# A change to a kernel

A Trainium2 kernel in Tile for eight cores. Each change is traced through the code before it is run; then its result is given, and at the end why.

## The reference

~~~python
import numpy as np
import jax
import jax.numpy as jnp
def _softmax(x, axis=-1):
    return jax.nn.softmax(x, axis=axis)
def _gelu(x):
    return jax.nn.gelu(x, approximate=True)
def _silu(x):
    return jax.nn.silu(x)
def _sigmoid(x):
    return jax.nn.sigmoid(x)
def _layernorm(x, axis=-1, eps=1e-05):
    m = jnp.mean(x, axis=axis, keepdims=True)
    v = jnp.var(x, axis=axis, keepdims=True)
    return (x - m) / jnp.sqrt(v + eps)
def _scatter_add(tgt, idx, src, axis=0):
    return tgt.at[idx].add(src)
def _segment_sum(src, seg, n):
    return jax.ops.segment_sum(src, seg, n)
kernel_name = 'mk_adj_resnorm_d2_adj_r2_8fed75'
def setup_float32(seed: int=0):
    np.random.seed(seed)
    _w = jnp.asarray
    def _rec_inputs():
        import jax
        import jax.numpy as jnp
        _gk = jax.random.key(0)
        x = -0.0005207 + 1.001 * jax.random.normal(jax.random.fold_in(_gk, 1), (8192, 128), jnp.float32)
        _a = jax.random.bernoulli(jax.random.fold_in(_gk, 2), 0.000976562, (8192, 8192))
        _a = jnp.logical_or(_a, jnp.eye(8192, dtype=bool))
        _af = _a.astype(jnp.float32)
        _af = _af * jax.random.uniform(jax.random.fold_in(_gk, 3), (8192, 8192), jnp.float32, 0.05, 1)
        adj = _af
        return (x, adj)
    x, adj = _rec_inputs()
    def _L0_gnn_setup():
        import jax, jax.numpy as jnp
        import numpy as np
        IN_DIM = 128
        OUT_DIM = 128
        N = 8192
        key = jax.random.key(0)
        k_x, k_adj, k_w, k_b = jax.random.split(key, 4)
        x = jax.random.normal(k_x, (N, IN_DIM), dtype=jnp.float32)
        adj = jax.random.uniform(k_adj, (N, N), dtype=jnp.float32)
        bound = 1.0 / np.sqrt(2 * IN_DIM)
        W = jax.random.uniform(k_w, (OUT_DIM, 2 * IN_DIM), dtype=jnp.float32, minval=-bound, maxval=bound)
        b = jax.random.uniform(k_b, (OUT_DIM,), dtype=jnp.float32, minval=-bound, maxval=bound)
        return {'x': x, 'adj': adj, 'W': W, 'b': b}
    _L0_gnn_all = _L0_gnn_setup()
    _L0_gnn_in = {k: v for k, v in _L0_gnn_all.items() if k in ('W', 'b')}
    del _L0_gnn_all
    def _L1_gnn_setup():
        import jax, jax.numpy as jnp
        import numpy as np
        ALPHA = 0.1
        N, F = (8192, 128)
        key = jax.random.key(0)
        k1, k2, k3 = jax.random.split(key, 3)
        x = jax.random.normal(k1, (N, F), dtype=jnp.float32)
        adj = jax.random.uniform(k2, (N, N), dtype=jnp.float32)
        h = jax.random.normal(k3, (N, F), dtype=jnp.float32)
        return {'x': x, 'adj': adj, 'h': h}
    _L1_gnn_all = _L1_gnn_setup()
    _L1_gnn_in = {k: v for k, v in _L1_gnn_all.items() if k in ('h',)}
    del _L1_gnn_all
    return {'x': x, 'adj': adj, 'L0_gnn_W': _L0_gnn_in['W'], 'L0_gnn_b': _L0_gnn_in['b'], 'L1_gnn_h': _L1_gnn_in['h']}
def reference_float32(x, adj, L0_gnn_W, L0_gnn_b, L1_gnn_h):
    import jax
    import jax.numpy as jnp
    def _L0_gnn_ref(x, adj, W, b):
        import jax, jax.numpy as jnp
        import numpy as np
        IN_DIM = 128
        OUT_DIM = 128
        N = 8192
        h_N = jnp.matmul(adj, x)
        h_cat = jnp.concatenate([x, h_N], axis=-1)
        out = jnp.maximum(jnp.einsum('nd,od->no', h_cat, W) + b, 0.0)
        return out
    def _L1_gnn_ref(x, adj, h):
        import jax, jax.numpy as jnp
        import numpy as np
        ALPHA = 0.1
        N, F = (8192, 128)
        return (1.0 - ALPHA) * (adj @ x) + ALPHA * h
    x = _layernorm(x + _L0_gnn_ref(x, adj, L0_gnn_W, L0_gnn_b), axis=-1)
    x = _layernorm(x + _L1_gnn_ref(x, adj, L1_gnn_h), axis=-1)
    return x
_drawn_inputs = setup_float32
def setup_float32(seed=0):
    import zlib
    import numpy as np
    out = dict(_drawn_inputs(seed))
    spreads = {}
    factors = {}
    for name, (base, spread) in spreads.items():
        noise = np.random.default_rng([zlib.crc32(name.encode()), seed]).standard_normal(out[name].shape)
        drawn = base * np.exp(spread * noise) if base else spread * noise
        out[name] = jnp.asarray(drawn.astype(out[name].dtype))
    for name, factor in factors.items():
        out[name] = (out[name] * factor).astype(out[name].dtype)
    return out
def setup_inputs():
    return {k: jnp.asarray(v).astype(jnp.bfloat16) for k, v in setup_float32(0).items()}
def reference(**inputs):
    out = reference_float32(**{k: v.astype(jnp.float32) for k, v in inputs.items()})
    return jax.tree.map(lambda v: v.astype(jnp.bfloat16), out)
~~~

## The kernel

This version passes the check below.

~~~python
from collections import deque
from contextlib import ExitStack
from concourse import bass, mybir
from concourse.masks import make_identity
FP = mybir.dt.float32
BF = mybir.dt.bfloat16
ALU = mybir.AluOpType
ACT = mybir.ActivationFunctionType
ENG = mybir.EngineType
GROUPS = [list(range(8))]
EPS = 1e-5
FINAL = ((0, 0), (0, 1), (2, 0), (2, 1))
NCH = 4
L1_PER_PIECE = 6
PREFETCH = 4
X1_LAG = 4
def input_shard_spec():
    return {
        "adj": (("core_a", "core_b", "hbm"), None),
        "L1_gnn_h": (("core_a", "core_b", "hbm"), None),
    }
def kernel(tc, ins, outs):
    nc = tc.nc
    x, adj, W, b, h = (ins[k] for k in ("x", "adj", "L0_gnn_W", "L0_gnn_b", "L1_gnn_h"))
    out = outs[0]
    pid = nc.sync.partition_id()
    with (
        tc.sbuf_pool(name="const", bufs=1) as cpool,
        tc.sbuf_pool(name="wk", bufs=2) as wk,
        tc.psum_pool(name="pacc", bufs=1) as pacc,
        tc.manual_schedule(engines={ENG.PE, ENG.DVE, ENG.Activation, ENG.SP, ENG.Pool}),
    ):
        idb = cpool.tile([128, 128], BF, name="idb")
        make_identity(nc, idb[:])
        ones = cpool.tile([1, 128], BF, name="ones")
        nc.gpsimd.memset(ones[:], 1.0)
        epst = cpool.tile([128, 1], FP, name="epst")
        nc.gpsimd.memset(epst[:], EPS)
        warm = cpool.tile([128, 1], FP, name="warm")
        nc.scalar.activation(warm[:], epst[:], ACT.Sqrt, bias=epst[:])
        wsb = cpool.tile([128, 256], BF, name="wsb")
        bsb = cpool.tile([1, 128], BF, name="bsb")
        xown = cpool.tile([128, 8, 128], BF, name="xown")
        hsb = cpool.tile([128, 8, 128], BF, name="hsb")
        wT = cpool.tile([128, 2, 128], BF, name="wT")
        xT = cpool.tile([128, 8, 128], BF, name="xT")
        adjT = [cpool.tile([128, 32, 256], FP, name=f"adjT{c}") for c in range(NCH)]
        x1all = [cpool.tile([128, 8, 2, 128], BF, name=f"x1all{c}") for c in range(NCH)]
        x1t = cpool.tile([128, 8, 128], FP, name="x1t")
        adjv = adj[:, :].rearrange("(c v q) (r g m) -> g q r c v m", c=32, v=8, g=4, m=256)
        xv = x[:, :].rearrange("(r p k) d -> p r (k d)", r=8, k=8)
        def slots(t, q):
            return t[:].rearrange("p (h k) d -> p k h d", h=2)[:, q]
        def evac(ps, name, scale):
            t = wk.tile([128, 2, 32, 4], BF, name=name)
            nc.scalar.mul(t[:], ps[:].rearrange("p (v2 h c) -> p h c v2", h=2, c=32), scale)
            return t[:].rearrange("p h c v -> p h (c v)")
        def ln_stats(y, n=2):
            st = wk.tile([128, n, 6], FP, name="st")
            mv = wk.tile([128, n, 2], FP, name="mv")
            rs = wk.tile([128, n, 1], FP, name="rs")
            for k in range(n):
                nc.vector.bn_stats(st[:, k, :], y[:, k, :])
            for k in range(n):
                nc.vector.bn_aggr(mv[:, k, :], st[:, k, :])
            nc.scalar.activation(rs[:], mv[:, :, 1:2], ACT.Sqrt, bias=epst[:])
            return mv, rs
        def ln_norm(y, mv, rs, dst, n=2):
            nc.vector.reciprocal(rs[:], rs[:])
            for k in range(n):
                nc.vector.tensor_scalar(dst[:, k, :], y[:, k, :], mv[:, k, 0:1], rs[:, k, 0:1],
                                        ALU.subtract, ALU.mult)
        acc = [pacc.tile([128, 256], FP, name=f"acc{c}") for c in range(NCH)]
        def mov(c, r, k):
            return adjT[c][:, r * 4 + k // 2, :].bitcast(BF).rearrange("p (i e) -> p e i", e=2)[:, k % 2, :]
        l1q = deque()
        def l1_unit(rc, kc):
            for r in range(8):
                for hh in range(2):
                    l1q.append((rc, kc, r, hh))
        def l1_run(n):
            while n and l1q:
                rc, kc, r, hh = l1q.popleft()
                nc.tensor.matmul(acc[rc][:], lhsT=x1all[kc][:, r, hh, :], rhs=mov(rc, r, kc + 4 * hh),
                                 start=(kc == 0 and r == 0 and hh == 0),
                                 stop=(kc == NCH - 2 and r == 7 and hh == 1))
                n -= 1
        st8 = {}
        def send(cc, i, every, mine):
            dst = every[:].rearrange("p r k d -> p r (k d)")
            inc = cc.remote_dma_broadcast_einops(dst, mine[:].rearrange("p k d -> p (k d)"),
                                                 remote_sem=cc.sems[i], repeat="R p f -> S p R f")
            cc.wait_inc(cc.sems[i], inc, acquire=[dst])
        def epi_w(c, hT):
            wp = pacc.tile([128, 2, 128], FP, name="wp", tag="misc", bufs=2)
            for hh in range(2):
                nc.tensor.matmul(wp[:, hh, :], lhsT=xT[:, c + 4 * hh, :], rhs=wT[:, 0, :], start=True, stop=False)
                nc.tensor.matmul(wp[:, hh, :], lhsT=ones[:], rhs=bsb[:], start=False, stop=False)
                nc.tensor.matmul(wp[:, hh, :], lhsT=hT[:, hh, :], rhs=wT[:, 1, :], start=False, stop=True)
            st8["wp"] = wp
        def epi_a(c):
            y = wk.tile([128, 2, 128], FP, name="y")
            nc.vector.scalar_tensor_tensor(y[:], st8["wp"][:], 0.0, slots(xown, c), ALU.max, ALU.add)
            st8["ln"] = (y, *ln_stats(y))
        def epi_b(c):
            x1 = wk.tile([128, 2, 128], BF, name="x1")
            ln_norm(*st8["ln"], x1)
            send(st8["cc"], c, x1all[c], x1)
            nc.gpsimd.tensor_add(slots(x1t, c), slots(x1t, c), x1[:])
        with (
            tc.sbuf_pool(name="xp", bufs=1) as xpool,
            tc.sbuf_pool(name="nat", bufs=6) as npool,
            tc.collective(replica_groups=GROUPS, shared_outs=[t[:] for t in x1all], sems=NCH) as cc,
        ):
            st8["cc"] = cc
            nats = deque()
            def load(n):
                if n >= 8 * NCH:
                    return
                c, r = n // 8, n % 8
                if c == 0:
                    nc.sync.dma_start(out=xall[:, r].rearrange("p k d -> p (k d)"), in_=xv[:, r, :])
                nt = npool.tile([128, 8, 256], BF, name="nat")
                for g in range(4):
                    (nc.gpsimd if g == 3 else nc.sync).dma_start(out=nt[32 * g:32 * g + 32], in_=adjv[g, c, r])
                nats.append(nt)
                if n == 3:
                    nc.sync.dma_start(out=wsb[:], in_=W[:, :])
                    nc.sync.dma_start(out=bsb[:], in_=b[:].unsqueeze(0))
                    nc.sync.dma_start(
                        out=xown[:].rearrange("p k d -> p (k d)"),
                        in_=x[bass.ds(pid * 1024, 1024), :].rearrange("(p k) d -> p (k d)", k=8))
                if n == 7:
                    nc.sync.dma_start(out=hsb[:].rearrange("p k d -> p (k d)"),
                                      in_=h[:, :].rearrange("(p k) d -> p (k d)", k=8))
            xall = xpool.tile([128, 8, 8, 128], BF, name="xall")
            for n in range(PREFETCH):
                load(n)
            for c in range(NCH):
                hps = pacc.tile([128, 256], FP, name="hps", tag="hps", bufs=2)
                for r in range(8):
                    load(c * 8 + r + PREFETCH)
                    nt = nats.popleft()
                    nc.vector.transpose(
                        adjT[c][:, r * 4:r * 4 + 4, :].rearrange("p s (v t) -> p v s t", t=32),
                        nt[:].bitcast(FP).rearrange("p v (t s) -> p v s t", s=4))
                    for k in range(8):
                        nc.tensor.matmul(hps[:], lhsT=xall[:, r, k, :], rhs=mov(c, r, k),
                                         start=(r == 0 and k == 0), stop=(r == 7 and k == 7))
                    if c == 0 and r == 4:
                        pw = pacc.tile([128, 4, 128], BF, name="pw", tag="misc", bufs=2)
                        for k in range(2):
                            nc.tensor.transpose(pw[:, k, :], wsb[:, k * 128:(k + 1) * 128], idb[:])
                        nc.scalar.copy(wT[:], pw[:, 0:2, :])
                        for gg in range(2):
                            px = pacc.tile([128, 4, 128], BF, name="px", tag="misc", bufs=2)
                            for k in range(4):
                                nc.tensor.transpose(px[:, k, :], xown[:, gg * 4 + k, :], idb[:])
                            nc.scalar.copy(xT[:, gg * 4:(gg + 1) * 4, :], px[:])
                    if c == 0 and r == 7:
                        nc.gpsimd.tensor_scalar(x1t[:], hsb[:], 0.1, None, ALU.mult)
                    if c > 0:
                        if r == 0:
                            epi_a(c - 1)
                            for kc in range(c - 1):
                                l1_unit(c - 1, kc)
                        if r == 1:
                            epi_b(c - 1)
                        if r == X1_LAG:
                            for rc in range(c):
                                l1_unit(rc, c - 1)
                        l1_run(L1_PER_PIECE)
                    if r == 7:
                        st8["hps"] = hps
                        hT = evac(hps, "hT", 1.0)
                        l1_run(4)
                        epi_w(c, hT)
            epi_a(NCH - 1)
            epi_b(NCH - 1)
            for kc in range(NCH - 1):
                l1_unit(NCH - 1, kc)
            l1_run(10000)
        with ExitStack() as ostack, tc.sbuf_pool(name="og", bufs=1) as opool:
            ov = out[:, :].rearrange("(r p k) d -> p r (k d)", r=8, k=8)
            kc = NCH - 1
            ogs = [opool.tile([128, 8, 2, 128], BF, name=f"og{gi}") for gi in range(len(FINAL))]
            cc = ostack.enter_context(tc.collective(replica_groups=GROUPS, shared_outs=[t[:] for t in ogs], sems=len(FINAL)))
            for gi, (q, hf) in enumerate(FINAL):
                oT = wk.tile([128, 2, 32, 4], BF, name="oT")
                for j in range(2):
                    rc = q + j
                    a = acc[rc][:].rearrange("p (v2 h c) -> p h v2 c", h=2, c=32)[:, hf]
                    for r in range(8):
                        for hh in range(2):
                            k = kc + 4 * hh
                            mv = adjT[rc][:, r * 4 + k // 2, :].bitcast(BF).rearrange(
                                "p (v2 h c e) -> p e h v2 c", h=2, c=32, e=2)[:, k % 2, hf]
                            nc.tensor.matmul(a, lhsT=x1all[kc][:, r, hh, :], rhs=mv,
                                             start=False, stop=True, skip_group_check=True)
                    nc.scalar.mul(oT[:, j], a.rearrange("p v c -> p c v"), 0.9)
                op = pacc.tile([128, 2, 128], BF, name="op", tag="misc", bufs=2)
                for j in range(2):
                    nc.tensor.transpose(op[:, j, :], oT[:, j].rearrange("p c v -> p (c v)"), idb[:])
                y = wk.tile([128, 2, 128], FP, name="y")
                k0 = q + 4 * hf
                nc.vector.tensor_add(y[:], op[:], x1t[:, k0:k0 + 2, :])
                mv, rs = ln_stats(y)
                o = wk.tile([128, 2, 128], BF, name="o")
                ln_norm(y, mv, rs, o)
                og = ogs[gi]
                send(cc, gi, og, o)
                nc.sync.dma_start(out=ov[:, :, k0 * 128:(k0 + 2) * 128], in_=og[:].rearrange("p r k d -> p r (k d)"))
~~~

## The check

Each version is built for the chip and then run in the instruction-level simulator with its race detector on. The run must end, and the outputs must be finite and agree with the reference within bounds. A version can fail by a data race, a semaphore race, a deadlock, NaN or inf, wrong values, a read of memory that it has not written, or a refusal by the build. The simulator fills memory that was never written with NaN and refuses most reads of bytes that still belong to an earlier tile. Tile gives a tile its slot at its first write; tiles of one tag take their slots in the order in which the code first writes them, while other ready work may be reordered; a deadlock over slots is found when the kernel is built. The race detector takes semaphore waits and drains, with what follows from them, as order. Queue order serves between TensorE's matmuls and transposes, except in the row-tile case below; on another engine it does not order a compute instruction's write after an earlier compute instruction's read, whatever the distance. It also counts as data races, when nothing orders them, two engines on one PSUM bank and 32-partition quadrant, reads included; two matmuls from different row tiles of one tiling mode into one bank and quadrant; and two Pool instructions in which different Q7 cores both read or both write the same 16 partitions, the cores being counted from each operand's start partition. A wait on an engine's compute instruction covers its earlier compute instructions. Most reads of SBUF or PSUM bytes last written under another tensor's name are refused, padding included.

## Change 1, to the kernel above

~~~diff
--- before.py
+++ after.py
@@ -9,21 +9,25 @@
 ENG = mybir.EngineType
 GROUPS = [list(range(8))]
 EPS = 1e-5
-FINAL = ((0, 0), (0, 1), (2, 0), (2, 1))
-NCH = 4
-L1_PER_PIECE = 6
+NQ = 8
+GR = ((0, 1), (2, 3), (4, 5), (6,), (7,))
+GOF = {q: (g, i) for g, qs in enumerate(GR) for i, q in enumerate(qs)}
+L1_PER_PIECE = 8
 PREFETCH = 4
-X1_LAG = 4
+X1_LAG = 5
+FILL = 12
 def input_shard_spec():
     return {
-        "adj": (("core_a", "core_b", "hbm"), None),
-        "L1_gnn_h": (("core_a", "core_b", "hbm"), None),
+        "adj": (("core_a", "core_b"), None),
+        "L1_gnn_h": (("core_a", "core_b"), None),
     }
 def kernel(tc, ins, outs):
     nc = tc.nc
     x, adj, W, b, h = (ins[k] for k in ("x", "adj", "L0_gnn_W", "L0_gnn_b", "L1_gnn_h"))
     out = outs[0]
     pid = nc.sync.partition_id()
+    blk = pid // 2
+    half = pid % 2
     with (
         tc.sbuf_pool(name="const", bufs=1) as cpool,
         tc.sbuf_pool(name="wk", bufs=2) as wk,
@@ -44,46 +48,46 @@
         hsb = cpool.tile([128, 8, 128], BF, name="hsb")
         wT = cpool.tile([128, 2, 128], BF, name="wT")
         xT = cpool.tile([128, 8, 128], BF, name="xT")
-        adjT = [cpool.tile([128, 32, 256], FP, name=f"adjT{c}") for c in range(NCH)]
-        x1all = [cpool.tile([128, 8, 2, 128], BF, name=f"x1all{c}") for c in range(NCH)]
+        adjT = [cpool.tile([128, 32, 128], FP, name=f"adjT{q}") for q in range(NQ)]
+        x1all = [cpool.tile([128, 8, len(qs), 128], BF, name=f"x1all{g}") for g, qs in enumerate(GR)]
         x1t = cpool.tile([128, 8, 128], FP, name="x1t")
-        adjv = adj[:, :].rearrange("(c v q) (r g m) -> g q r c v m", c=32, v=8, g=4, m=256)
-        xv = x[:, :].rearrange("(r p k) d -> p r (k d)", r=8, k=8)
-        def slots(t, q):
-            return t[:].rearrange("p (h k) d -> p k h d", h=2)[:, q]
-        def evac(ps, name, scale):
-            t = wk.tile([128, 2, 32, 4], BF, name=name)
-            nc.scalar.mul(t[:], ps[:].rearrange("p (v2 h c) -> p h c v2", h=2, c=32), scale)
-            return t[:].rearrange("p h c v -> p h (c v)")
-        def ln_stats(y, n=2):
-            st = wk.tile([128, n, 6], FP, name="st")
-            mv = wk.tile([128, n, 2], FP, name="mv")
-            rs = wk.tile([128, n, 1], FP, name="rs")
+        adjv = adj[:, :].rearrange("(p b k) (a g m) -> b k a g p m", p=128, b=2, a=4, g=4)
+        xv = x[:, :].rearrange("(a p k) d -> a p k d", a=4, k=16)
+        hv = h[:, :].rearrange("(p b k) d -> b p k d", b=2, k=8)
+        def ln_stats(y, n):
+            st = wk.tile([128, n, 6], FP, name=f"st{n}")
+            mv = wk.tile([128, n, 2], FP, name=f"mv{n}")
+            rs = wk.tile([128, n, 1], FP, name=f"rs{n}")
             for k in range(n):
                 nc.vector.bn_stats(st[:, k, :], y[:, k, :])
             for k in range(n):
                 nc.vector.bn_aggr(mv[:, k, :], st[:, k, :])
             nc.scalar.activation(rs[:], mv[:, :, 1:2], ACT.Sqrt, bias=epst[:])
             return mv, rs
-        def ln_norm(y, mv, rs, dst, n=2):
+        def ln_norm(y, mv, rs, dst, n):
             nc.vector.reciprocal(rs[:], rs[:])
             for k in range(n):
                 nc.vector.tensor_scalar(dst[:, k, :], y[:, k, :], mv[:, k, 0:1], rs[:, k, 0:1],
                                         ALU.subtract, ALU.mult)
-        acc = [pacc.tile([128, 256], FP, name=f"acc{c}") for c in range(NCH)]
-        def mov(c, r, k):
-            return adjT[c][:, r * 4 + k // 2, :].bitcast(BF).rearrange("p (i e) -> p e i", e=2)[:, k % 2, :]
+        acc = [pacc.tile([128, 4, 128], FP, name=f"acc{i}") for i in range(2)]
+        def blockT(q, a, kk):
+            return adjT[q][:, a * 8 + kk // 2, :].bitcast(BF).rearrange("p (i e) -> p e i", e=2)[:, kk % 2, :]
         l1q = deque()
-        def l1_unit(rc, kc):
-            for r in range(8):
-                for hh in range(2):
-                    l1q.append((rc, kc, r, hh))
+        todo = [(rc, kc) for rc in range(NQ) for kc in range(NQ)]
+        started, loaded, known = set(), set(), set()
+        def l1_more():
+            for u in list(todo):
+                if u[0] in loaded and u[1] in known:
+                    todo.remove(u)
+                    l1q.extend((*u, r) for r in range(8))
         def l1_run(n):
             while n and l1q:
-                rc, kc, r, hh = l1q.popleft()
-                nc.tensor.matmul(acc[rc][:], lhsT=x1all[kc][:, r, hh, :], rhs=mov(rc, r, kc + 4 * hh),
-                                 start=(kc == 0 and r == 0 and hh == 0),
-                                 stop=(kc == NCH - 2 and r == 7 and hh == 1))
+                rc, kc, r = l1q.popleft()
+                g, i = GOF[kc]
+                nc.tensor.matmul(acc[rc // 4][:, rc % 4, :], lhsT=blockT(rc, r // 2, 8 * (r % 2) + kc),
+                                 rhs=x1all[g][:, r, i, :], start=rc not in started,
+                                 stop=(kc == NQ - 1 and r == 7), skip_group_check=True)
+                started.add(rc)
                 n -= 1
         st8 = {}
         def send(cc, i, every, mine):
@@ -91,122 +95,129 @@
             inc = cc.remote_dma_broadcast_einops(dst, mine[:].rearrange("p k d -> p (k d)"),
                                                  remote_sem=cc.sems[i], repeat="R p f -> S p R f")
             cc.wait_inc(cc.sems[i], inc, acquire=[dst])
-        def epi_w(c, hT):
-            wp = pacc.tile([128, 2, 128], FP, name="wp", tag="misc", bufs=2)
-            for hh in range(2):
-                nc.tensor.matmul(wp[:, hh, :], lhsT=xT[:, c + 4 * hh, :], rhs=wT[:, 0, :], start=True, stop=False)
-                nc.tensor.matmul(wp[:, hh, :], lhsT=ones[:], rhs=bsb[:], start=False, stop=False)
-                nc.tensor.matmul(wp[:, hh, :], lhsT=hT[:, hh, :], rhs=wT[:, 1, :], start=False, stop=True)
-            st8["wp"] = wp
-        def epi_a(c):
-            y = wk.tile([128, 2, 128], FP, name="y")
-            nc.vector.scalar_tensor_tensor(y[:], st8["wp"][:], 0.0, slots(xown, c), ALU.max, ALU.add)
-            st8["ln"] = (y, *ln_stats(y))
-        def epi_b(c):
-            x1 = wk.tile([128, 2, 128], BF, name="x1")
-            ln_norm(*st8["ln"], x1)
-            send(st8["cc"], c, x1all[c], x1)
-            nc.gpsimd.tensor_add(slots(x1t, c), slots(x1t, c), x1[:])
+        def epi_w(q, hT):
+            g, i = GOF[q]
+            if i == 0:
+                st8["wp"] = pacc.tile([128, 2, 128], FP, name="wp", tag="misc", bufs=2)
+            wp = st8["wp"]
+            nc.tensor.matmul(wp[:, i, :], lhsT=xT[:, q, :], rhs=wT[:, 0, :], start=True, stop=False)
+            nc.tensor.matmul(wp[:, i, :], lhsT=ones[:], rhs=bsb[:], start=False, stop=False)
+            nc.tensor.matmul(wp[:, i, :], lhsT=hT[:], rhs=wT[:, 1, :], start=False, stop=True)
+        def epi_a(g):
+            qs = GR[g]
+            n = len(qs)
+            y = wk.tile([128, n, 128], FP, name=f"y{n}")
+            nc.vector.scalar_tensor_tensor(y[:], st8["wp"][:, 0:n, :], 0.0, xown[:, qs[0]:qs[0] + n, :], ALU.max, ALU.add)
+            st8["ln"] = (y, *ln_stats(y, n))
+        def epi_b(g):
+            qs = GR[g]
+            n = len(qs)
+            x1 = wk.tile([128, n, 128], BF, name=f"x1{n}")
+            ln_norm(*st8["ln"], x1, n)
+            send(st8["cc"], g, x1all[g], x1)
+            sl = x1t[:, qs[0]:qs[0] + n, :]
+            nc.gpsimd.tensor_add(sl, sl, x1[:])
         with (
             tc.sbuf_pool(name="xp", bufs=1) as xpool,
             tc.sbuf_pool(name="nat", bufs=6) as npool,
-            tc.collective(replica_groups=GROUPS, shared_outs=[t[:] for t in x1all], sems=NCH) as cc,
+            tc.collective(replica_groups=GROUPS, shared_outs=[t[:] for t in x1all], sems=len(GR)) as cc,
         ):
             st8["cc"] = cc
             nats = deque()
             def load(n):
-                if n >= 8 * NCH:
+                if n >= 4 * NQ:
                     return
-                c, r = n // 8, n % 8
-                if c == 0:
-                    nc.sync.dma_start(out=xall[:, r].rearrange("p k d -> p (k d)"), in_=xv[:, r, :])
-                nt = npool.tile([128, 8, 256], BF, name="nat")
+                q, a = n // 4, n % 4
+                if q == 0:
+                    nc.sync.dma_start(out=xall[:, a].rearrange("p k d -> p (k d)"),
+                                      in_=xv[a].rearrange("p k d -> p (k d)"))
+                nt = npool.tile([128, 4, 512], BF, name="nat")
                 for g in range(4):
-                    (nc.gpsimd if g == 3 else nc.sync).dma_start(out=nt[32 * g:32 * g + 32], in_=adjv[g, c, r])
+                    nc.sync.dma_start(
+                        out=nt[32 * g:32 * g + 32],
+                        in_=adjv[bass.ds(half, 1), q, a, g].rearrange("b (c v) m -> c (b v) m", v=4))
                 nats.append(nt)
-                if n == 3:
+                if n == 2:
                     nc.sync.dma_start(out=wsb[:], in_=W[:, :])
                     nc.sync.dma_start(out=bsb[:], in_=b[:].unsqueeze(0))
                     nc.sync.dma_start(
                         out=xown[:].rearrange("p k d -> p (k d)"),
-                        in_=x[bass.ds(pid * 1024, 1024), :].rearrange("(p k) d -> p (k d)", k=8))
-                if n == 7:
+                        in_=x[bass.ds(blk * 2048, 2048), :].rearrange("(p b k) d -> b p (k d)", b=2, k=8)[bass.ds(half, 1)]
+                        .rearrange("b p f -> p (b f)"))
+                if n == 5:
                     nc.sync.dma_start(out=hsb[:].rearrange("p k d -> p (k d)"),
-                                      in_=h[:, :].rearrange("(p k) d -> p (k d)", k=8))
-            xall = xpool.tile([128, 8, 8, 128], BF, name="xall")
+                                      in_=hv[bass.ds(half, 1)].rearrange("b p k d -> p (b k d)"))
+            xall = xpool.tile([128, 4, 16, 128], BF, name="xall")
             for n in range(PREFETCH):
                 load(n)
-            for c in range(NCH):
-                hps = pacc.tile([128, 256], FP, name="hps", tag="hps", bufs=2)
-                for r in range(8):
-                    load(c * 8 + r + PREFETCH)
-                    nt = nats.popleft()
-                    nc.vector.transpose(
-                        adjT[c][:, r * 4:r * 4 + 4, :].rearrange("p s (v t) -> p v s t", t=32),
-                        nt[:].bitcast(FP).rearrange("p v (t s) -> p v s t", s=4))
-                    for k in range(8):
-                        nc.tensor.matmul(hps[:], lhsT=xall[:, r, k, :], rhs=mov(c, r, k),
-                                         start=(r == 0 and k == 0), stop=(r == 7 and k == 7))
-                    if c == 0 and r == 4:
-                        pw = pacc.tile([128, 4, 128], BF, name="pw", tag="misc", bufs=2)
-                        for k in range(2):
-                            nc.tensor.transpose(pw[:, k, :], wsb[:, k * 128:(k + 1) * 128], idb[:])
-                        nc.scalar.copy(wT[:], pw[:, 0:2, :])
-                        for gg in range(2):
-                            px = pacc.tile([128, 4, 128], BF, name="px", tag="misc", bufs=2)
-                            for k in range(4):
-                                nc.tensor.transpose(px[:, k, :], xown[:, gg * 4 + k, :], idb[:])
-                            nc.scalar.copy(xT[:, gg * 4:(gg + 1) * 4, :], px[:])
-                    if c == 0 and r == 7:
-                        nc.gpsimd.tensor_scalar(x1t[:], hsb[:], 0.1, None, ALU.mult)
-                    if c > 0:
-                        if r == 0:
-                            epi_a(c - 1)
-                            for kc in range(c - 1):
-                                l1_unit(c - 1, kc)
-                        if r == 1:
-                            epi_b(c - 1)
-                        if r == X1_LAG:
-                            for rc in range(c):
-                                l1_unit(rc, c - 1)
-                        l1_run(L1_PER_PIECE)
-                    if r == 7:
-                        st8["hps"] = hps
-                        hT = evac(hps, "hT", 1.0)
-                        l1_run(4)
-                        epi_w(c, hT)
-            epi_a(NCH - 1)
-            epi_b(NCH - 1)
-            for kc in range(NCH - 1):
-                l1_unit(NCH - 1, kc)
-            l1_run(10000)
+            ready = {}
+            for n in range(4 * NQ):
+                q, a = n // 4, n % 4
+                if a == 0:
+                    hps = pacc.tile([128, 128], FP, name="hps", tag="hps", bufs=2)
+                load(n + PREFETCH)
+                nt = nats.popleft()
+                nc.vector.transpose(
+                    adjT[q][:, a * 8:a * 8 + 8, :].rearrange("p s (t v) -> p v s t", v=4),
+                    nt[:].bitcast(FP).rearrange("p v (t s) -> p v s t", s=8))
+                for kk in range(16):
+                    nc.tensor.matmul(hps[:], lhsT=xall[:, a, kk, :], rhs=blockT(q, a, kk),
+                                     start=(a == 0 and kk == 0), stop=(a == 3 and kk == 15))
+                if n == 2:
+                    pw = pacc.tile([128, 4, 128], BF, name="pw", tag="misc", bufs=2)
+                    for k in range(2):
+                        nc.tensor.transpose(pw[:, k, :], wsb[:, k * 128:(k + 1) * 128], idb[:])
+                    nc.scalar.copy(wT[:], pw[:, 0:2, :])
+                    for gg in range(2):
+                        px = pacc.tile([128, 4, 128], BF, name="px", tag="misc", bufs=2)
+                        for k in range(4):
+                            nc.tensor.transpose(px[:, k, :], xown[:, gg * 4 + k, :], idb[:])
+                        nc.scalar.copy(xT[:, gg * 4:(gg + 1) * 4, :], px[:])
+                if n == 6:
+                    nc.gpsimd.tensor_scalar(x1t[:], hsb[:], 0.1, None, ALU.mult)
+                for act in ready.pop(n, ()):
+                    act()
+                l1_more()
+                l1_run(L1_PER_PIECE)
+                if a == 3:
+                    loaded.add(q)
+                    hT = wk.tile([128, 128], BF, name="hT")
+                    nc.scalar.copy(hT[:], hps[:])
+                    l1_run(4)
+                    epi_w(q, hT)
+                    g, i = GOF[q]
+                    if i == len(GR[g]) - 1:
+                        ready.setdefault(n + 1, []).append(lambda g=g: epi_a(g))
+                        ready.setdefault(n + 2, []).append(lambda g=g: epi_b(g))
+                        ready.setdefault(n + X1_LAG, []).append(lambda g=g: known.update(GR[g]))
+            for n in sorted(ready):
+                for act in ready[n]:
+                    if n <= 4 * NQ + 1:
+                        act()
+            known.update(range(NQ - 1))
+            loaded.update(range(NQ))
+            l1_more()
+            l1_run(8 * FILL)
+            known.add(NQ - 1)
+            l1_more()
+            rest = sorted(l1q, key=lambda u: GOF[u[0]][0])
+            l1q.clear()
         with ExitStack() as ostack, tc.sbuf_pool(name="og", bufs=1) as opool:
-            ov = out[:, :].rearrange("(r p k) d -> p r (k d)", r=8, k=8)
-            kc = NCH - 1
-            ogs = [opool.tile([128, 8, 2, 128], BF, name=f"og{gi}") for gi in range(len(FINAL))]
-            cc = ostack.enter_context(tc.collective(replica_groups=GROUPS, shared_outs=[t[:] for t in ogs], sems=len(FINAL)))
-            for gi, (q, hf) in enumerate(FINAL):
-                oT = wk.tile([128, 2, 32, 4], BF, name="oT")
-                for j in range(2):
-                    rc = q + j
-                    a = acc[rc][:].rearrange("p (v2 h c) -> p h v2 c", h=2, c=32)[:, hf]
-                    for r in range(8):
-                        for hh in range(2):
-                            k = kc + 4 * hh
-                            mv = adjT[rc][:, r * 4 + k // 2, :].bitcast(BF).rearrange(
-                                "p (v2 h c e) -> p e h v2 c", h=2, c=32, e=2)[:, k % 2, hf]
-                            nc.tensor.matmul(a, lhsT=x1all[kc][:, r, hh, :], rhs=mv,
-                                             start=False, stop=True, skip_group_check=True)
-                    nc.scalar.mul(oT[:, j], a.rearrange("p v c -> p c v"), 0.9)
-                op = pacc.tile([128, 2, 128], BF, name="op", tag="misc", bufs=2)
-                for j in range(2):
-                    nc.tensor.transpose(op[:, j, :], oT[:, j].rearrange("p c v -> p (c v)"), idb[:])
-                y = wk.tile([128, 2, 128], FP, name="y")
-                k0 = q + 4 * hf
-                nc.vector.tensor_add(y[:], op[:], x1t[:, k0:k0 + 2, :])
-                mv, rs = ln_stats(y)
-                o = wk.tile([128, 2, 128], BF, name="o")
-                ln_norm(y, mv, rs, o)
-                og = ogs[gi]
-                send(cc, gi, og, o)
-                nc.sync.dma_start(out=ov[:, :, k0 * 128:(k0 + 2) * 128], in_=og[:].rearrange("p r k d -> p r (k d)"))
+            ov = out[:, :].rearrange("(a p b k) d -> b p a (k d)", a=4, b=2, k=8)
+            ogs = [opool.tile([128, 8, len(qs), 128], BF, name=f"og{g}") for g, qs in enumerate(GR)]
+            cc = ostack.enter_context(tc.collective(replica_groups=GROUPS, shared_outs=[t[:] for t in ogs], sems=len(GR)))
+            for g, qs in enumerate(GR):
+                n, k0 = len(qs), qs[0]
+                l1q.extend(u for u in rest if u[0] in qs)
+                l1_run(10000)
+                y = wk.tile([128, n, 128], FP, name=f"y{n}")
+                nc.vector.scalar_tensor_tensor(y[:], acc[k0 // 4][:, k0 % 4:k0 % 4 + n, :], 0.9, x1t[:, k0:k0 + n, :],
+                                               ALU.mult, ALU.add)
+                mv, rs = ln_stats(y, n)
+                o = wk.tile([128, n, 128], BF, name=f"o{n}")
+                ln_norm(y, mv, rs, o, n)
+                og = ogs[g]
+                send(cc, g, og, o)
+                for bb in range(2):
+                    nc.sync.dma_start(out=ov[bb, :, :, k0 * 128:(k0 + n) * 128],
+                                      in_=og[:].rearrange("p (a b) k d -> b p a (k d)", b=2)[bb])
~~~

### Trace

1. Hunks in order.
 - Constants: `NQ = 8`, `GR` with five groups, `GOF` mapping chunk to (group, index), `X1_LAG = 5`, `FILL = 12`. Shards become four-way. `blk = pid // 2`, `half = pid % 2`.
 - Tiles: `adjT` is 8 × [128,32,128] FP; `x1all` has one tile per group; new views `adjv`, `xv`, `hv`; statistics tiles are named by `n`.
 - PSUM: `acc` shrinks from four tiles to two of [128,4,128] FP; `blockT` replaces `mov`.
 - L1: queue of (rc, kc, r), `start=rc not in started`, `skip_group_check=True`.
 - Epilogues work per group; `wp` is shared by two chunks; there are five semaphores.
 - Loads: all from SP; `nat` is [128,4,512]. The loop is flat over n = 0..31 with a `ready` dictionary.
 - Tail: per group, `acc` read directly by VectorE, five sends, two stores each.

2. Space. PSUM: `acc` 2 banks, `misc` 2, `hps` 2, so 6 of 8. SBUF per partition: idb, ones, epst, warm, wsb, bsb about 1,344 B; xown, hsb, xT, wT 6,656; adjT 8 × 16,384 = 131,072; x1all 16,384; x1t 4,096; xall 16,384; nat 6 × 4,096 = 24,576. `wk`: hT 512, y2 2,048, y1 1,024, x12 1,024, x11 512, o2 1,024, o1 512, statistics about 448, so 7,104. The sum is 207,616 against about 208 KiB. It fits; any scratch of `make_identity` is not printed.

3. Does the transposed layout match x? The local adj row is p*16 + b*8 + k; the column is a*2048 + g*512 + m. The DMA puts row index p = 4c+v at partition 32g+c, slot v. Bitcast to FP, pair index is 8t+s. The 32×32 transpose sends (c, t) to partition 32g+t, column 4c+v of slot s. That partition then holds column a*2048 + (32g+t)*16 + 2s+e, and kk = 2s+e. `xall[:, a, kk]` on partition p is row a*2048 + p*16 + kk. They agree, and output column 4c+v is p, in natural order. `hps` is therefore [d, row], which is what `lhsT=hT[:]` needs.

4. Is the dynamic view legal? `adjv[bass.ds(half, 1), q, a, g]` leaves b (size 1), p, m; `c (b v) m` merges b of size 1 with v. Strides differ, but b has one element. How the builder merges it is not printed; some refusal risk remains. `hv` and `xown` merge b with a contiguous remainder (stride 1024 = k*d), so those are plain.

5. Do the gathered rows match? Rank r has blk = r//2, half = r%2, and its chunk kc is global row (r//2)*2048 + p*16 + 8*(r%2) + kc. `blockT(rc, r // 2, 8 * (r % 2) + kc)` selects just that. `ov` uses `(a p b k)` and og uses `(a b)` for r: consistent, provided pid numbers pairs as the shard spec does.

6. Does an epilogue overwrite another's state? Group 0 closes at n=7 (q=1): epi_a at 8, epi_b at 9, known at 12. Group 2 closes at 23, epi_a at 24, before q=6 allocates the next `wp` at 27. Group 3 closes at 27: 28, 29, 32. Group 4 closes at 31: 32, 33, 36. After the loop keys 32 and 33 run under `n <= 4 * NQ + 1`; key 36 is skipped and covered by `known.add(NQ - 1)`. In `wp`, chunk i=1's `start=True` clears the bank's bits, but chunk i=0 has already had its third matmul, so nothing is lost there.

7. Can the same be said of `acc`? One `acc` tile is 4*128*4 = 2,048 B, a whole bank, holding accumulators for rc 0..3 (the other tile, 4..7). Each rc issues its own `start=True`. The trips: at n=12 `known` = {0,1}, `loaded` = {0,1,2}. `l1_more` queues (0,0),(0,1),(1,0),(1,1),(2,0),(2,1), each 8 matmuls. `l1_run(8)`:
 - n=12: (0,0), r=0 with start; columns 0..127 of bank acc0 are set, r=1..7 add.
 - n=13: (0,1) adds.
 - n=14: (1,0), r=0 with start, because 1 is not in `started`.

8. What does that start clear? The Trainium skill's PSUM page says `first_mm` clears the written bits of the whole 2 KiB bank over the quadrants written, not the data. M=128 covers all four quadrants. So rc 0's bits go clear while its sum sits there. n=15 runs (1,1) and four matmuls of (2,0), whose first start clears rc 1's bits as well.

9. Does rc 0 accumulate again? Yes. Group 1 closes at n=15 and {2,3} becomes known at n=20; then (0,2) is queued. Its r=0 matmul has `start=False` because 0 is in `started`. The bit is clear, so it overwrites columns 0..127, dropping all 16 products of kc = 0 and 1. Rows of rc 0 lose those neighbours, including their own diagonal term at kc=0.

10. Could queue order save it by finishing each rc first? No: rc 0 needs kc = 7, known only after the loop, while every other rc starts earlier. A middle trip, the second bank: rc 4 is loaded at n=19, rc 5 at n=23, and both start before kc = 6 or 7 is available, so the same loss occurs. Only an accumulator whose start is the last in its bank and before which no sum existed (rc 3, rc 7) is intact. `skip_group_check=True` removes the group check on exactly these matmuls. No memset or reseed of `acc` is printed.

11. Is the result still finite? The overwritten data are ordinary sums; every column is written before the tail reads it. Finite, yes.

12. Tail: VectorE reads `acc[k0 // 4]` for group 0 while TensorE next writes group 1 in the same bank. They share one tile, so the framework's bank tracking serializes the pair; no collision. VectorE takes one PSUM input (`acc`) and x1t from SBUF: legal. Each of five semaphores is used once per collective.

13. Weighing: layout, space, epilogue order and the tail all close, save a small doubt on the size-1 merge in step 4. The certain fault on every schedule is the shared bank with one start per rc. Lost terms carry weights of 0.05 to 1 on unit-size values, including diagonals, well above bf16 rounding even after the layer norm. The forecast is finite but wrong outputs.

Verdict before the run: it gives wrong values (chance of passing: 6 in 100).

### Result

The version gave wrong values.

~~~text
AssertionError: relative error 2.987452e-01 > 2e-2
assert 0.29874515582853195 < 0.02
~~~

## Trying a fix

Steps 7 to 9 found it: `start=rc not in started` fires four times in each full-bank `acc` tile, which explains the finite 2.987452e-01 against 2e-2. The start has to be issued once per bank, keyed by `rc // 4`; later chunks' first matmuls then overwrite on clear bits.

~~~diff
--- before.py
+++ after.py
@@ -86,7 +86,7 @@
                 g, i = GOF[kc]
                 nc.tensor.matmul(acc[rc // 4][:, rc % 4, :], lhsT=blockT(rc, r // 2, 8 * (r % 2) + kc),
-                                 rhs=x1all[g][:, r, i, :], start=rc not in started,
+                                 rhs=x1all[g][:, r, i, :], start=rc // 4 not in started,
                                  stop=(kc == NQ - 1 and r == 7), skip_group_check=True)
-                started.add(rc)
+                started.add(rc // 4)
                 n -= 1
         st8 = {}
~~~

The first matmul of rc 0 clears bank 0 and that of rc 4 clears bank 1. Each other chunk owns 128 columns no matmul has touched since, so its first product overwrites and the remaining 63 add. No tile, byte or instruction is added. The layouts, the 64 units of eight matmuls and the tail recount correctly. The remaining risk is a second value error or race hidden behind the first message; it looks small. Chance of passing: 93 in 100.

The patched version passed the check.

The run confirms one start per `acc` bank and the layouts, unit order and tail that the forecast recounted; the patched version was not run on a chip. The patch cures the fault: no earlier chunk's bits are cleared while it still has terms to add. It adds no wait and gives up no part of the change. `acc` is written only in `l1_run`, so no other place needs it.

## Why change 1 failed

By the Trainium skill's PSUM page, `first_mm` clears the written bits, not the data, of the whole bank on every quadrant written, and a later matmul without it overwrites there. Before the change each `acc` tile had a single start, and two live tiles never share a bank. A chip would be harmed too: the page reports this as measured on trn2, with wrong numbers and no error.

The trace in hindsight. The forecast was right; steps 8 and 9 decided it. Step 10 is false in three places. "every other rc starts earlier": by the end of the loop 108 matmuls queued from n=20 on have run, and after `FILL` 204, while (6,0) is the 225th, so chunks 6 and 7 start in the tail, after kc = 7 is known. For rc 5, "the same loss occurs": no start hits its bank again before group 2 is read. Intact as "(rc 3, rc 7)": 3, 5, 6 and 7 are intact; 0, 1 and 2 lose 16 products each, and 4 loses 32, cleared by the start of chunk 5 at n=31. Reaching the comparison settles the refusal risk of step 4 and the scratch doubt of step 2; the patched version keeps step 5's pid order and passes.

To carry over. When several accumulators share a PSUM bank, list every matmul with `start=True` on that bank in issue order, and check whether any other accumulator in the quadrants that it writes has already begun and still has terms to add.
